# A change to a kernel

A Trainium2 kernel in raw Bass. Each change is traced through the code before it is run; then its result is given, and at the end why.

## The inputs

From the reference program:

~~~python
kernel_name = 'mk_gnn_resnorm_d4_gnn_r32_36c5e9'
~~~

The reference program's inputs, by name, type and shape:

~~~text
x: float32 [3125, 16]
src: int32 [103125]
dst: int32 [103125]
edge_attr_16: float32 [103125, 16]
edge_attr_6: float32 [103125, 6]
L0_gnn_W_msg: float32 [16, 256]
L0_gnn_b_msg: float32 [256]
L0_gnn_W_attn: float32 [16, 256]
L0_gnn_b_attn: float32 [256]
L1_gnn_kW1: float32 [6, 128]
L1_gnn_kb1: float32 [128]
L1_gnn_kW2: float32 [128, 128]
L1_gnn_kb2: float32 [128]
L1_gnn_kW3: float32 [128, 256]
L1_gnn_kb3: float32 [256]
L1_gnn_root_W: float32 [4, 16, 16]
L1_gnn_root_b: float32 [4, 16]
L2_gnn_eps1: float32 []
L2_gnn_w1a: float32 [16, 16]
L2_gnn_b1a: float32 [16]
L2_gnn_w1b: float32 [16, 16]
L2_gnn_b1b: float32 [16]
L2_gnn_eps2: float32 []
L2_gnn_w2a: float32 [16, 16]
L2_gnn_b2a: float32 [16]
L2_gnn_w2b: float32 [16, 16]
L2_gnn_b2b: float32 [16]
L3_gnn_W1: float32 [6, 64]
L3_gnn_b1: float32 [64]
L3_gnn_W2: float32 [64, 256]
L3_gnn_b2: float32 [256]
L3_gnn_bias: float32 [16]
L3_gnn_gamma: float32 [16]
L3_gnn_beta: float32 [16]
~~~

## The kernel

This version passes the check below. Parts that the changes do not touch are left out, as marked.

~~~python
import concourse.bass as bass
from concourse import mybir
from contextlib import ExitStack
N = 3125
E = 103125
F = 16
P = 128
HI = -(-N // P)
NF = HI * F
NPAD = HI * P
CH = 512
TPC = CH // P
C = 4 * (-(-E // (4 * CH)))
T = C * TPC
EP = C * CH
W = F * F
HALF = W // 2
KD = 128
EH = 64
D16, D6 = 16, 6
DEPTH = 4
LN_EPS = 1e-5
# ... lines 23 to 33 stand in the diff
            if c >= lag:
                stage(c - lag, (c - lag) % 4, (c - lag) // 4)
    with eng.Fori(0, (C - lead) // 4) as i:
        for j in range(4):
            for stage, lag in stages:
                at = lead + j - lag
                stage(i * 4 + at, at % 4, i + at // 4)
    for c in range(C, C + max(lag for _, lag in stages)):
        for stage, lag in stages:
            if c - lag < C:
                stage(c - lag, (c - lag) % 4, (c - lag) // 4)
def turn(b, r):
# ... lines 46 to 60 stand in the diff
        def sb(name, shape, dt=f32):
            return ctx.enter_context(nc.sbuf_tensor(name, shape, dt))
        def sem(name):
            return ctx.enter_context(nc.semaphore(name))
# ... lines 65 to 80 stand in the diff
        kw1_sb = sb("kw1_sb", [D6 + 1, KD])
        kw2_sb = sb("kw2_sb", [P, KD])
        kb2_sb = sb("kb2_sb", [P, 1])
        kw3_sb = sb("kw3_sb", [P, W])
        l3w1_sb = sb("l3w1_sb", [D6 + 1, EH])
# ... lines 86 to 88 left out
        xn = sb("xn", [P, CH])
        nodes = sb("nodes", [P, CH])
# ... lines 91 to 93 left out
        st = sb("st", [P, 6, HI])
        fs = sb("fs", [P, 4, F])
        inv_deg = sb("inv_deg", [P, HI])
        inv_deg1 = sb("inv_deg1", [P, HI])
# ... lines 98 to 113 stand in the diff
        e1 = [area(6), area(7)]
        dd = [area(8), area(9)]
        rel = [area(10), area(11)]
        aa, bb = [area(12), area(13)], [area(14), area(15)]
# ... lines 118 to 142 stand in the diff
        edges_loaded = sem("edges_loaded")
        consts_made = sem("consts_made")
        start_made = sem("start_made")
        start_stored = sem("start_stored")
        setup_chain = sem("setup_chain")
# ... lines 148 to 156 stand in the diff
        a_xe, a_x, a_xr = sem("a_xe_ready"), sem("a_x_ready"), sem("a_xr_ready")
        a_wa, a_wm = sem("a_wa_ready"), sem("a_wm_ready")
        a_e2, a_e1, a_m, a_u = sem("a_e2_ready"), sem("a_e1_ready"), sem("a_m_ready"), sem("a_u_ready")
        a_carry, a_d = sem("a_carry_ready"), sem("a_d_ready")
        a_rel, a_ab = sem("a_rel_ready"), sem("a_ab_ready")
        a_be, a_q = sem("a_be_ready"), sem("a_q_ready")
        a_t, a_rows = sem("a_transposed"), sem("a_rows_ready")
        a_end = sem("a_end_index_ready")
        a_sent = sems("a_sums_sent", 2)
        sums_loaded = sem("sums_loaded")
        m6_loaded = sems("m6_loaded", 2)
        n_h1ps, n_h1, n_h2ps, n_h2 = sem("n_h1ps"), sem("n_h1"), sem("n_h2ps"), sem("n_h2")
        n_stored = sems("n_h2_stored", 2)
        hb_loaded = sems("hb_loaded", 2)
# ... lines 171 to 177 stand in the diff
        act_in, act_out = sem("act_in"), sem("act_out")
        node_chain = sem("node_chain")
        nodes_ready = sem("nodes_ready")
        table_stored = sem("table_stored")
        out_stored = sem("out_stored")
        N_LOADS = 14
        block = ctx.enter_context(nc.Block())
# ... lines 185 to 191 stand in the diff
            sp.dma_start(kb2_sb[:, :], kb2).then_inc(loaded, 16)
            sp.dma_start(con[:, :], consts).then_inc(loaded, 16)
            sp.dma_start(kw3_sb[:, :], kw3).then_inc(loaded, 16)
            sp.dma_start(kb3_f, kb3.partition_broadcast(P)).then_inc(loaded, 16)
            sp.dma_start(wa_sb[:, :], w_attn).then_inc(loaded, 16)
            sp.dma_start(wm_sb[:, :], w_msg).then_inc(loaded, 16)
            sp.dma_start(l3w1_sb[:, :], l3w1).then_inc(loaded, 16)
# ... lines 199 to 201 left out
            sp.dma_start(eps_sb[:, :], eps).then_inc(loaded, 16)
            sp.wait_ge(consts_made, 1)
# ... lines 204 to 214 stand in the diff
                if started(c, 2):
                    sp.wait_ge(a_e1, c - 1)
                sp.dma_start(e16[q], ef16[:, bass.ds(c * CH, CH)]).then_inc(a_e16[q], 16)
# ... lines 218 to 224 left out
            for p in range(1, PHASES):
# ... lines 226 to 228 left out
                def load_m6(c, b, r, p=p):
# ... lines 230 to 232 left out
                    sp.dma_start(m6[q], ef6[:, bass.ds(c * CH, CH)]).then_inc(m6_loaded[q], 16)
                def store_h2(c, b, r):
                    sp.wait_ge(n_h2, c + 1)
                    sp.dma_start(h2_d[bass.ds(c, 1), :, :].rearrange("o p n -> (o p) n"), hb[b % 2]).then_inc(n_stored[b % 2], 16)
                def load_hidden(c, b, r, p=p):
# ... lines 238 to 251 stand in the diff
            sp.dma_start(out[(HI - 1) * P:N, :], nodes[0:N - (HI - 1) * P, (HI - 1) * F:NF]).then_inc(out_stored, 16)
# ... lines 253 to 273 stand in the diff
                            xg[:, b, k * F:(k + 1) * F], None, tables[p],
                            bass.IndirectOffsetOnAxis(ap=idx[:, b, k:k + 1], axis=0)).then_inc(xg_loaded[b], 16)
                def send_sums(c, b, r):
                    q = b % 2
                    if started(c, 2):
                        pool.wait_ge(a_sent[q], turn(b, r) * (16 * TPC))
                    pool.nop(nofuse=True)
                    g.tensor_copy(idx_end[:, q, :], end_row[:, bass.ds(c * TPC, TPC)]).then_inc(a_end, 1)
                    pool.wait_ge(a_end, c + 1)
                    pool.wait_ge(a_rows, c * TPC + TPC)
# ... lines 284 to 296 stand in the diff
            def expand(c, b, r):
                act.wait_ge(xg_loaded[b], (r + 1) * (16 * TPC))
# ... lines 299 to 320 left out
                s.activation(aa[q], rel[1], ACT.Exp, scale=-1.0).then_inc(a_ab, 1)
            def copy_rows(c, b, r):
# ... lines 323 to 331 stand in the diff
                nonlocal n_copy
                n_copy += 1
                act.wait_ge(zt_ready, n_copy)
                s.copy(zt_sb[:, :], ps_t).then_inc(zt_copied, 1)
            def fn(dst_ap, src_ap, func):
# ... lines 337 to 339 left out
                s.activation(dst_ap, src_ap, func).then_inc(act_out, 1)
            fn(st[:, 3, :], st[:, 2, :], ACT.Sqrt)
            def gelu1(c, b, r):
# ... lines 343 to 362 stand in the diff
            fn(st[:, 3, :], st[:, 2, :], ACT.Sqrt)
            act.wait_ge(nodes_ready, L3)
# ... lines 365 to 377 stand in the diff
                q = b % 2
# ... lines 379 to 381 left out
                for h in range(2):
                    for k in range(TPC):
                        last = te.transpose(ps_x[:, h * CH + k * P:h * CH + (k + 1) * P],
# ... lines 385 to 394 left out
                for h in range(2):
                    last = te.matmul(ps_wm[:, h * CH:(h + 1) * CH], wm_sb[:, h * HALF:(h + 1) * HALF], e16[q], start=True, stop=True)
                last.then_inc(a_wm, 1)
            def rows(c, b, r):
                pe.wait_ge(a_q, c + 1)
                for k in range(TPC):
                    if started(c, 1) or k >= 2:
                        pe.wait_ge(a_rows, c * TPC + k - 1)
                    for n, part in enumerate((ss[b % 2], qq[b % 2])):
                        for h in range(2):
                            last = te.transpose(ps_rows[k % 2][:, n * W + h * HALF:n * W + (h + 1) * HALF],
# ... lines 406 to 424 stand in the diff
                n_dense += 1
                pe.wait_ge(z_ready, n_dense)
                for q in range(4):
                    last = te.transpose(ps_t[:, q * P:(q + 1) * P], nodes[:, q * P:(q + 1) * P], ident)
                last.then_inc(zt_ready, 1)
                pe.wait_ge(zt_copied, n_dense)
                for q in range(4):
                    last = te.matmul(ps_o[:, q * P:(q + 1) * P], zt_sb[:, q * P:(q + 1) * P], nw[:, wi, :], start=True, stop=True)
# ... lines 433 to 444 stand in the diff
                        pe.wait_ge(n_h2, c)
                    te.matmul(ps_h2, kw2_sb[:, :], h1[b % 2], start=True, stop=True).then_inc(n_h2ps, 1)
                def weights(c, b, r, p=p):
# ... lines 448 to 451 left out
                    pe.wait_ge(w_free, c + (p - 1) * C + 1)
                    for k in range(TPC):
                        o = ps_w[b % 2][:, k * W:(k + 1) * W]
                        te.matmul(o, hb[b % 2][:, k * P:(k + 1) * P], kw3_sb[:, :], start=True, stop=False)
                        last = te.matmul(o, ones_rows[:, :], kb3_rows[:, :], start=False, stop=True)
# ... lines 457 to 465 stand in the diff
                    for k in range(TPC):
# ... lines 467 to 482 stand in the diff
                    dense(W_1A)
# ... lines 484 to 492 left out
        def _(dve):
# ... lines 494 to 496 left out
                def done(op, wait=True):
                    n[0] += 1
                    op.then_inc(chain, 1)
                    if wait:
                        dve.wait_ge(chain, base + n[0])
# ... lines 502 to 514 left out
            done(v.tensor_tensor(kb3_r, kb3_r, kb3_m, ALU.subtract))
            for row, part in ((0, kb3_h), (32, kb3_m), (64, kb3_r)):
# ... lines 517 to 534 stand in the diff
                dve.wait_ge(a_wa, c + 1)
# ... lines 536 to 538 left out
                v.tensor_tensor(e2, ps_wa, xr[q], ALU.mult).then_inc(a_e2, 1)
# ... lines 540 to 543 left out
                for h in range(2):
                    last = v.tensor_tensor_scan(mm[:, h, 1:CH + 1], neg[q], e2[:, h * CH:(h + 1) * CH],
# ... lines 546 to 557 left out
            def sums(c, b, r):
# ... lines 559 to 565 left out
                for dst_ap, src_ap in ((ss, bb[q]), (qq, be)):
                    for h in range(2):
                        at = slice(h * CH, (h + 1) * CH)
                        before = dst_ap[1 - q][:, (h + 1) * CH - 1:(h + 1) * CH] if started(c, 1) else 0.0
                        last = v.tensor_tensor_scan(dst_ap[q][:, at], aa[q][:, at], src_ap[:, at], before, ALU.mult, ALU.add)
# ... lines 571 to 576 left out
            def blocks(ap):
                return ap.rearrange("p (h f) -> p h f", f=F)
            def over_f(ap):
                return ap.unsqueeze(2).broadcast_to([P, HI, F])
# ... lines 581 to 587 stand in the diff
                dve.sem_inc(act_in, 1)
# ... lines 589 to 609 left out
            done(v.tensor_tensor(num, num, den, ALU.mult))
# ... lines 611 to 618 stand in the diff
                    for q in range(2):
# ... lines 620 to 657 stand in the diff
                    done(v.tensor_tensor(inv_deg[:, :], st[:, 1, :], inv_deg1[:, :], ALU.mult))
                if p < L2:
# ... lines 660 to 712 left out
def kernel(**inputs):
# ... lines 714 to 727 left out
    src = np.zeros(EP, np.int32)
    src[:E] = a['src']
    dst = np.full(EP, NPAD, np.int32)
    dst[:E] = a['dst']
    nxt = np.full(EP, -1, np.int32)
# ... lines 733 to 738 stand in the diff
        for q in range(P // F):
            node_w[q * F:(q + 1) * F, n, q * F:(q + 1) * F] = m
    rows = list(a['L1_gnn_root_b']) + [a[f'L2_gnn_{k}'] for k in ('b1a', 'b1b', 'b2a', 'b2b')] + \
        [a[f'L3_gnn_{k}'] for k in ('bias', 'gamma', 'beta')]
    node_b = np.ascontiguousarray(np.broadcast_to(np.stack(rows), (P, NBR, F)))
    eps = np.ascontiguousarray(np.broadcast_to(np.stack([a['L2_gnn_eps1'], a['L2_gnn_eps2']]), (P, 2)))
# ... lines 745 to 755 stand in the diff
        'kw1': with_bias(a['L1_gnn_kW1'], a['L1_gnn_kb1']),
        'kw2': a['L1_gnn_kW2'], 'kb2': a['L1_gnn_kb2'].reshape(KD, 1),
# ... lines 758 to 772 left out
~~~

## The check

Each version is built for the chip and then run in the instruction-level simulator with its race detector on. The run must end, and the outputs must be finite and agree with the reference within bounds. A version can fail by a data race, a semaphore race, a deadlock, NaN or inf, wrong values, a read of memory that it has not written, or a refusal by the build. The simulator fills memory that was never written with NaN and refuses most reads of bytes that still belong to an earlier tile.

## Change 1, to the kernel above

~~~diff
--- before.py
+++ after.py
@@ -23,11 +23,29 @@
 BN_EPS = 1e-5
 NEG = -3.0e38
 FAR = 1 << 20
+CB = C // 2
+LT = 2 * TPC
+SW = 2 * W + 1
+GROUP = 8
+NG = CH // (GROUP * F)
 PHASES = 1 + DEPTH + 2 + 1
 L0, L1, L2, L3 = 0, 1, 1 + DEPTH, 3 + DEPTH
 W_ROOT, W_1A, W_1B, W_2A, W_2B, NWM = 0, 4, 5, 6, 7, 8
 B_ROOT, B_1A, B_1B, B_2A, B_2B, B_BIAS, B_GAMMA, B_BETA, NBR = 0, 4, 5, 6, 7, 8, 9, 10, 11
-K_ID, K_IOTA, K_SEL, K_VALID, NK = 0, P, 2 * P, 2 * P + F, 2 * P + F + HI
+K_ID, K_IOTA, K_VALID, K_KEY, NK = 0, P, 2 * P, 2 * P + HI, 2 * P + HI + CH // (8 * F)
+def by_pe(p):
+    if p == L0:
+        return ()
+    return (1, 3) if p in (L2, L2 + 1) else (3,)
+def fetched(p, b):
+    return sum(C // 4 for q in range(p) if b not in by_pe(q))
+GB = [0] * PHASES
+KB = [[0, 0] for _ in range(PHASES)]
+for _p in range(1, PHASES):
+    GB[_p] = GB[_p - 1] + len(by_pe(_p - 1)) * (C // 4)
+    KB[_p] = [KB[_p - 1][_q] + (C // 4) * sum(_b // 2 == _q for _b in by_pe(_p - 1)) for _q in range(2)]
+def nth(bs, b, r):
+    return r * len(bs) + bs.index(b)
 def pipeline(eng, stages, lead=4):
     for c in range(lead):
         for stage, lag in stages:
@@ -46,15 +64,18 @@
     return r * 2 + b // 2
 def started(c, n):
     return not isinstance(c, int) or c >= n
-def gnn_resnorm(nc, x, src_t, dst_t, dst_next_t, dst_row, dst_prev_row, ef16, ef6, w_attn, w_msg,
+def gnn_resnorm(nc, x, src_t, dst_t, dst_next_t, dst_row, dst_prev_row, src_row, dst_last, dst_after, edge_no, ef16, ef6, w_attn, w_msg,
                 kw1, kw2, kb2, kw3, kb3, l3w1, l3w2, node_w, node_b, eps, consts, out):
-    f32, bf16, i32 = mybir.dt.float32, mybir.dt.bfloat16, mybir.dt.int32
+    f32, bf16, f16, i32 = mybir.dt.float32, mybir.dt.bfloat16, mybir.dt.float16, mybir.dt.int32
     ALU, ACT, X = mybir.AluOpType, mybir.ActivationFunctionType, mybir.AxisListType.X
     v, s, g, te = nc.vector, nc.scalar, nc.gpsimd, nc.tensor
     tables = [x] + [nc.dram_tensor(f"node_table_{p}", (NPAD, F), f32, kind="Internal").ap()
                     for p in range(1, PHASES)]
     start_d = nc.dram_tensor("start_mask", (EP,), f32, kind="Internal").ap()
-    sums_d = nc.dram_tensor("softmax_sums", (NPAD, 2 * W), f32, kind="Internal").ap()
+    sums_d = nc.dram_tensor("softmax_sums", (NPAD, SW), f32, kind="Internal").ap()
+    dst_d = nc.dram_tensor("dst_half", (EP,), f16, kind="Internal").ap()
+    key_d = nc.dram_tensor("src_key", (EP,), f16, kind="Internal").ap()
+    y_d = {w: nc.dram_tensor(f"tile_sums_{w}", (EP + 1, w), f32, kind="Internal").ap() for w in (F, F + 1)}
     h2_d = nc.dram_tensor("edge_hidden", (C, P, CH), f32, kind="Internal").ap()
     ctx = ExitStack()
     with ctx:
@@ -65,16 +86,16 @@
         def sems(name, n):
             return [sem(f"{name}_{k}") for k in range(n)]
         src_sb = sb("src_sb", [P, T], i32)
-        dlo = sb("dlo", [P, T])
-        dhi = sb("dhi", [P, T])
+        dcol = sb("dcol", [P, T])
         end_row = sb("end_row", [P, T], i32)
+        last_row = sb("last_row", [P, HI], i32)
         con = sb("con", [P, NK])
         ident, iota = con[:, K_ID:K_ID + P], con[:, K_IOTA:K_IOTA + P]
-        sel, valid = con[:, K_SEL:K_SEL + F], con[:, K_VALID:K_VALID + HI]
+        valid, key_of = con[:, K_VALID:K_VALID + HI], con[:, K_KEY:K_KEY + NG]
         nw = sb("nw", [P, NWM, P])
         nb = sb("nb", [P, NBR, F])
         eps_sb = sb("eps_sb", [P, 2])
-        zer = sb("zer", [P, CH])
+        zer = sb("zer", [P, SW])
         ones = sb("ones", [P, P])
         wa_sb = sb("wa_sb", [D16 + 1, W])
         wm_sb = sb("wm_sb", [D16 + 1, W])
@@ -98,16 +119,19 @@
         idx = sb("idx", [P, 4, TPC], i32)
         idx_end = sb("idx_end", [P, 2, TPC], i32)
         xg = sb("xg", [P, 4, TPC * F])
-        msg = sb("msg", [P, TPC, F])
+        msg = sb("msg", [P, 2, TPC, F + 1])
+        last_sb = sb("last_sb", [CB, 2, LT], i32)
         arena = sb("arena", [P, 30 * 2 * CH])
         def area(k, n=2 * CH):
             return arena[:, k * 2 * CH:k * 2 * CH + n]
         def halves(k, rows=P):
             return [arena[0:rows, k * 2 * CH + q * CH:k * 2 * CH + (q + 1) * CH] for q in range(2)]
-        dst_i, nxt_i, row_i, prv_i, tmp_i = (area(k, T).bitcast(i32) for k in range(5))
-        start, end_f = area(5, T), area(6, T)
-        kb3_f, kb3_r = area(7, W), area(8, W)
-        kb3_h, kb3_m = (area(k, W // 2).bitcast(bf16) for k in (9, 10))
+        dst_i, nxt_i, row_i, prv_i, tmp_i, src_i = (area(k, T).bitcast(i32) for k in range(6))
+        start, end_f = area(6, T), area(7, T)
+        drow_h = area(8, T // 2).bitcast(f16)
+        kb3_f, kb3_r = area(9, W), area(10, W)
+        kb3_h, kb3_m = (area(k, W // 2).bitcast(bf16) for k in (11, 12))
+        key_h = area(13, T // 2).bitcast(f16)
         e16, neg = halves(0, D16 + 1), halves(1)
         xr = [area(2), area(3)]
         e2, u = area(4), area(5)
@@ -118,25 +142,39 @@
         be = area(16)
         ss, qq = [area(17), area(18)], [area(19), area(20)]
         xe = [area(21), area(22)]
-        rows_sq = [[halves(23 + 2 * q + k // 2)[k % 2] for k in range(TPC)] for q in range(2)]
-        mm = arena[:, 27 * 2 * CH:27 * 2 * CH + 2 * (CH + 1)].rearrange("p (h n) -> p h n", h=2)
-        sq = arena[:, 0:HI * 2 * W].rearrange("p (h c) -> p h c", h=HI)
-        ohi = arena[:, 15 * 1024:15 * 1024 + T * HI // 2].bitcast(bf16).rearrange("p (t h) -> p t h", h=HI)
+        rows_sq = arena[:, 23 * 1024:23 * 1024 + 2 * TPC * SW].rearrange("p (q k c) -> p q k c", q=2, k=TPC)
+        mm = arena[:, 28 * 1024:28 * 1024 + 2 * (CH + 1)].rearrange("p (h n) -> p h n", h=2)
+        e_no = area(29, T)
+        sq = arena[:, 0:HI * SW].rearrange("p (h c) -> p h c", h=HI)
         hb = halves(0)
         prod = area(1)
         m6 = halves(2, D6 + 1)
         h1 = halves(3)
         h3 = halves(4, EH + 1)
-        oh = [halves(5)[q].rearrange("p (k n) -> p k n", k=TPC) for q in range(2)]
-        mv = [arena[:, (6 + 2 * q) * 1024:(6 + 2 * q) * 1024 + TPC * (NF + HI)].rearrange("p (k n) -> p k n", k=TPC)
-              for q in range(2)]
+        same = [h.rearrange("p (k n) -> p k n", k=TPC) for h in halves(5)]
+        drow = [area(k, CH).bitcast(f16) for k in (6, 7)]
+        keys = [arena[:, (8 + q) * 1024:(8 + q) * 1024 + CH // 2].bitcast(f16) for q in range(2)]
+        hot = area(10).bitcast(bf16).rearrange("p (g n) -> p g n", g=NG)
+        picked = area(11, CH)
+        ysum = [h[:, 0:TPC * (F + 1)] for h in halves(12)]
+        xs = [arena[:, 13 * 1024 + k * CH // 2:13 * 1024 + (k + 1) * CH // 2].bitcast(bf16) for k in range(3)]
+        xs_r = area(14, CH)
+        yg, agg = (h[:, 0:HI * (F + 1)] for h in halves(15))
+        lrow = arena[0:CB, 16 * 1024:16 * 1024 + LT * (F + 1)]
+        lmv = arena[0:CB, 17 * 1024:17 * 1024 + LT * HI * (F + 1)]
+        sel8 = arena[:, 21 * 1024:21 * 1024 + T * GROUP // 2].bitcast(bf16).rearrange("p (t h) -> p t h", h=GROUP)
+        l_lo = arena[0:CB, 25 * 1024:25 * 1024 + LT * P].rearrange("p (t n) -> p t n", t=LT)
+        l_hi = arena[0:CB, 26 * 1024:26 * 1024 + LT * HI].rearrange("p (t h) -> p t h", t=LT)
+        l_f = arena[0:CB, 26 * 1024 + 512:26 * 1024 + 512 + 4 * LT].rearrange("p (n t) -> p n t", n=4)
+        l_i = arena[0:CB, 26 * 1024 + 600:26 * 1024 + 600 + LT].bitcast(i32)
+        s_i, s_f = area(27, T).bitcast(i32), area(28, T)
         psum = ctx.enter_context(nc.psum_tensor("psum", [P, 8 * CH], f32))
         def bank(k, n=CH):
             return psum[:, k * CH:k * CH + n]
         ps_x, ps_wa, ps_wm = bank(0, 2 * CH), bank(2, 2 * CH), bank(4, 2 * CH)
         ps_rows = [bank(6), bank(7)]
         ps_w = [bank(0, 2 * CH), bank(2, 2 * CH)]
-        ps_h1, ps_h2 = [bank(4), bank(5)], bank(6)
+        ps_h1, ps_h2, ps_g, ps_y = bank(4), bank(5), bank(6), bank(7, TPC * (F + 1))
         ps_t, ps_o = bank(4), bank(5)
         ps_agg = bank(7)
         loaded = sem("loaded")
@@ -148,9 +186,15 @@
         setup_done = sem("setup_done")
         idx_ready = sem("idx_ready")
         xg_loaded = sems("xg_loaded", 4)
-        mv_ready = sem("mv_ready")
-        mv_free = sem("mv_free")
-        agg_ready = sem("agg_ready")
+        drow_loaded, key_loaded = sems("drow_loaded", 2), sems("key_loaded", 2)
+        xs_ready = sem("xs_ready")
+        hot_ready, picks_ready, picked_ready, pick_done = sem("hot_ready"), sem("picks_ready"), sem("picked_ready"), sem("pick_done")
+        msg_ready = sem("msg_ready")
+        y_ready, y_copied = sem("y_ready"), sem("y_copied")
+        y_stored = sems("y_stored", 2)
+        zero_rows_stored = sem("zero_rows_stored")
+        last_loaded, lmv_ready = sem("last_loaded"), sem("lmv_ready")
+        yg_loaded, agg_ready = sem("yg_loaded"), sem("agg_ready")
         sums_zeroed = sem("sums_zeroed")
         a_e16 = sems("a_e16_loaded", 2)
         a_neg = sems("a_neg_loaded", 2)
@@ -171,7 +215,6 @@
         h3ps_ready, h3_ready = sem("h3ps_ready"), sem("h3_ready")
         w_ready = sem("w_ready")
         w_free = sem("w_free")
-        m_sum = sem("message_ready")
         bias_rows = sem("bias_rows")
         z_ready, zt_ready, zt_copied, dense_ready = sem("z_ready"), sem("zt_ready"), sem("zt_copied"), sem("dense_ready")
         col_in, col_out = sem("col_in"), sem("col_out")
@@ -185,7 +228,8 @@
         @block.sync
         def _(sp):
             for dst_ap, src_ap in ((dst_i, dst_t), (nxt_i, dst_next_t), (row_i, dst_row),
-                                   (prv_i, dst_prev_row), (src_sb[:, :], src_t)):
+                                   (prv_i, dst_prev_row), (src_sb[:, :], src_t), (src_i, src_row),
+                                   (last_sb[:, 0, :], dst_last), (last_sb[:, 1, :], dst_after), (e_no, edge_no)):
                 sp.dma_start(dst_ap, src_ap).then_inc(edges_loaded, 16)
             sp.dma_start(kw1_sb[:, :], kw1).then_inc(loaded, 16)
             sp.dma_start(kw2_sb[:, :], kw2).then_inc(loaded, 16)
@@ -204,11 +248,14 @@
             sp.dma_start(xn[:, 0:(HI - 1) * F].rearrange("p (h f) -> p h f", f=F),
                          x[0:(HI - 1) * P, :].rearrange("(h p) f -> p h f", p=P)).then_inc(loaded, 16)
             sp.dma_start(xn[0:N - (HI - 1) * P, (HI - 1) * F:NF], x[(HI - 1) * P:N, :]).then_inc(loaded, 16)
-            sp.wait_ge(start_made, 1)
-            sp.dma_start(start_d.rearrange("(p t) -> p t", p=P), start).then_inc(start_stored, 16)
+            sp.wait_ge(start_made, 3)
+            for dst_ap, src_ap in ((start_d, start), (dst_d, drow_h), (key_d, key_h)):
+                sp.dma_start(dst_ap.rearrange("(p t) -> p t", p=P), src_ap).then_inc(start_stored, 16)
             sp.wait_ge(setup_chain, 2)
             sp.dma_start(sums_d.rearrange("(h p) c -> p h c", p=P),
-                         zer[:, :].unsqueeze(1).broadcast_to([P, HI, CH])).then_inc(sums_zeroed, 16)
+                         zer[:, :].unsqueeze(1).broadcast_to([P, HI, SW])).then_inc(sums_zeroed, 16)
+            for w in (F, F + 1):
+                sp.dma_start(y_d[w][EP:EP + 1, :], zer[0:1, 0:w]).then_inc(zero_rows_stored, 16)
             sp.wait_ge(setup_done, 1)
             def load_l0(c, b, r):
                 q = b % 2
@@ -238,14 +285,42 @@
                     sp.wait_ge(w_free, c + (p - 1) * C + 1)
                     sp.dma_start(hb[b % 2], h2_d[bass.ds(c, 1), :, :].rearrange("o p n -> (o p) n"))\
                       .then_inc(hb_loaded[b % 2], 16)
+                def load_rows(c, b, r, p=p):
+                    idx_c, q = c + (p - 1) * C, b // 2
+                    if b % 2 == 0:
+                        if started(c, 4):
+                            sp.wait_ge(msg_ready, idx_c - 2)
+                            sp.nop(nofuse=True)
+                        sp.dma_start(drow[q], dst_d[bass.ds(c * CH, 2 * CH)].partition_broadcast(P)).then_inc(drow_loaded[q], 16)
+                    if b in by_pe(p):
+                        if started(c, 4):
+                            sp.wait_ge(hot_ready, nth(by_pe(p), b, r) + GB[p] + 1 - len(by_pe(p)))
+                            sp.nop(nofuse=True)
+                        sp.dma_start(keys[q], key_d[bass.ds(c * CH, CH)].partition_broadcast(P)).then_inc(key_loaded[q], 16)
+                def store_y(c, b, r, p=p):
+                    sp.wait_ge(y_copied, c + (p - 1) * C + 1)
+                    w = F + 1 if p == 1 else F
+                    sp.dma_start(y_d[w][bass.ds(c * CH, CH), :].rearrange("(p k) f -> p (k f)", k=TPC),
+                                 ysum[b % 2][:, 0:TPC * w]).then_inc(y_stored[b % 2], 16)
                 if p == 1:
-                    pipeline(sp, [(load_m6, 0), (store_h2, 3)])
+                    stages = [(load_m6, 0), (load_rows, 0), (store_h2, 3), (store_y, 3)]
+                elif p < L2:
+                    stages = [(load_hidden, 0), (load_rows, 0), (store_y, 3)]
+                elif p < L3:
+                    stages = [(load_rows, 0), (store_y, 3)]
+                else:
+                    stages = [(load_m6, 0), (load_rows, 0), (store_y, 3)]
+                pipeline(sp, stages)
+                if p == 1:
                     for q in range(2):
                         sp.wait_ge(n_stored[q], 16 * (C // 2))
-                elif p < L2:
-                    pipeline(sp, [(load_hidden, 0)])
-                elif p == L3:
-                    pipeline(sp, [(load_m6, 0)])
+                for q in range(2):
+                    sp.wait_ge(y_stored[q], 16 * (C // 2) * p)
+                w = F + 1 if p == 1 else F
+                lasts = y_d[w][0:EP, :].rearrange("(n p r) f -> p n r f", n=2, r=CH)[:, :, CH - TPC:CH, :]
+                for n in range(2):
+                    sp.dma_start(lrow[:, n * TPC * w:(n + 1) * TPC * w],
+                                 lasts[:, n, :, :].rearrange("p r f -> p (r f)")).then_inc(last_loaded, 16)
             sp.wait_ge(nodes_ready, PHASES)
             sp.dma_start(out[0:(HI - 1) * P, :].rearrange("(h p) f -> p h f", p=P),
                          nodes[:, 0:(HI - 1) * F].rearrange("p (h f) -> p h f", f=F)).then_inc(out_stored, 16)
@@ -253,21 +328,24 @@
             sp.wait_ge(out_stored, 32)
         @block.gpsimd
         def _(pool):
-            pool.wait_ge(edges_loaded, 16 * 5)
+            pool.wait_ge(edges_loaded, 16 * 9)
             pool.wait_ge(setup_done, 1)
             for p in range(PHASES):
                 if p:
                     pool.wait_ge(table_stored, 16 * p)
-                def gather(c, b, r, p=p):
+                mine = tuple(b for b in range(4) if b not in by_pe(p))
+                def gather(c, b, r, p=p, mine=mine):
+                    if b not in mine:
+                        return
                     if p == L0 and started(c, 4):
                         pool.wait_ge(a_xe, c - 3)
                     elif p in (L2, L2 + 1) and started(c, 4):
-                        pool.wait_ge(mv_ready, c + (p - 1) * C - 3)
+                        pool.wait_ge(y_ready, c + (p - 1) * C - 3)
                     elif started(c, 4):
                         pool.wait_ge(w_free, c + (p - 1 if p < L2 else DEPTH) * C - 1)
                     pool.nop(nofuse=True)
                     g.tensor_copy(idx[:, b, :], src_sb[:, bass.ds(c * TPC, TPC)]).then_inc(idx_ready, 1)
-                    pool.wait_ge(idx_ready, c + p * C + 1)
+                    pool.wait_ge(idx_ready, nth(mine, b, r) + sum(fetched(p, k) for k in range(4)) + 1)
                     pool.nop(nofuse=True)
                     for k in range(TPC):
                         pool.indirect_dma_start(
@@ -284,13 +362,22 @@
                     pool.nop(nofuse=True)
                     for k in range(TPC):
                         pool.indirect_dma_start(
-                            sums_d, bass.IndirectOffsetOnAxis(ap=idx_end[:, q, k:k + 1], axis=0), rows_sq[q][k], None,
+                            sums_d, bass.IndirectOffsetOnAxis(ap=idx_end[:, q, k:k + 1], axis=0), rows_sq[:, q, k, :], None,
                             bounds_check=NPAD - 1, oob_is_err=False).then_inc(a_sent[q], 16)
                 if p == L0:
                     pool.wait_ge(sums_zeroed, 16)
                     pipeline(pool, [(gather, 0), (send_sums, 5)], lead=8)
                 else:
                     pipeline(pool, [(gather, 0)])
+                    for q in range(2):
+                        pool.wait_ge(y_stored[q], 16 * (C // 2) * p)
+                    pool.wait_ge(zero_rows_stored, 32)
+                    pool.wait_ge(nodes_ready, 1)
+                    w = F + 1 if p == 1 else F
+                    for h in range(HI):
+                        pool.indirect_dma_start(
+                            yg[:, h * w:(h + 1) * w], None, y_d[w],
+                            bass.IndirectOffsetOnAxis(ap=last_row[:, h:h + 1], axis=0)).then_inc(yg_loaded, 16)
         @block.scalar
         def _(act):
             act.wait_ge(loaded, 16 * (N_LOADS + 1))
@@ -323,9 +410,10 @@
                 q = b % 2
                 if started(c, 2):
                     act.wait_ge(a_sent[q], turn(b, r) * (16 * TPC))
+                s.copy(rows_sq[:, q, :, 2 * W:SW], e_no[:, bass.ds(c * TPC, TPC)].unsqueeze(2))
                 for k in range(TPC):
                     act.wait_ge(a_t, c * TPC + k + 1)
-                    s.copy(rows_sq[q][k], ps_rows[k % 2]).then_inc(a_rows, 1)
+                    s.copy(rows_sq[:, q, k, 0:2 * W], ps_rows[k % 2]).then_inc(a_rows, 1)
             pipeline(act, [(expand, 0), (copy_x, 1), (exps, 2), (copy_rows, 3)], lead=8)
             n_copy = n_fn = 0
             def copy_zt():
@@ -343,20 +431,31 @@
                 act.wait_ge(n_h1ps, c + 1)
                 if started(c, 2):
                     act.wait_ge(n_h2ps, c - 1)
-                s.activation(h1[b % 2], ps_h1[b % 2], ACT.Gelu_apprx_tanh).then_inc(n_h1, 1)
+                s.activation(h1[b % 2], ps_h1, ACT.Gelu_apprx_tanh).then_inc(n_h1, 1)
             def gelu2(c, b, r):
                 act.wait_ge(n_h2ps, c + 1)
                 if started(c, 2):
                     act.wait_ge(n_stored[b % 2], turn(b, r) * 16)
                     act.wait_ge(w_free, c + 1)
                 s.activation(hb[b % 2], ps_h2, ACT.Gelu_apprx_tanh, bias=kb2_sb[:, 0:1]).then_inc(n_h2, 1)
-            act.wait_ge(nodes_ready, 1)
-            pipeline(act, [(gelu1, 0), (gelu2, 1)])
+            def copy_y(p):
+                def copy(c, b, r):
+                    q, w = b % 2, F + 1 if p == 1 else F
+                    act.wait_ge(y_ready, c + (p - 1) * C + 1)
+                    if started(c, 2):
+                        act.wait_ge(y_stored[q], (turn(b, r) + (p - 1) * (C // 2)) * 16)
+                    s.copy(ysum[q][:, 0:TPC * w], ps_y[:, 0:TPC * w]).then_inc(y_copied, 1)
+                return copy
             for i in range(DEPTH):
+                act.wait_ge(nodes_ready, i + 1)
+                pipeline(act, [(gelu1, 0), (gelu2, 1), (copy_y(1), 3)] if i == 0 else [(copy_y(i + 1), 0)])
                 copy_zt()
                 fn(nodes[:, 0:NF], t1[:, 0:NF], ACT.Gelu_apprx_tanh)
             fn(st[:, 3, :], st[:, 2, :], ACT.Sqrt)
-            for i in range(4):
+            for p in (L2, L2 + 1):
+                act.wait_ge(nodes_ready, p)
+                pipeline(act, [(copy_y(p), 0)])
+                copy_zt()
                 copy_zt()
             fn(t2[:, 0:NF], t1[:, 0:NF], ACT.Exp)
             fn(st[:, 3, :], st[:, 2, :], ACT.Ln)
@@ -365,13 +464,12 @@
             def relu3(c, b, r):
                 act.wait_ge(h3ps_ready, c + 1)
                 act.wait_ge(w_free, c + DEPTH * C + 1)
-                s.activation(h3[b % 2][0:EH, :], ps_h1[b % 2][0:EH, :], ACT.Relu).then_inc(h3_ready, 1)
-            pipeline(act, [(relu3, 0)])
+                s.activation(h3[b % 2][0:EH, :], ps_h1[0:EH, :], ACT.Relu).then_inc(h3_ready, 1)
+            pipeline(act, [(relu3, 0), (copy_y(L3), 2)])
             fn(fs[:, 3, :], fs[:, 2, :], ACT.Sqrt)
             fn(st[:, 3, :], st[:, 2, :], ACT.Sqrt)
         @block.tensor
         def _(pe):
-            pe.sem_inc(mv_free, 2)
             pe.wait_ge(loaded, 16 * (N_LOADS + 1))
             pe.wait_ge(consts_made, 2)
             def project(c, b, r):
@@ -406,19 +504,6 @@
                                                 part[:, h * CH + k * P:h * CH + (k + 1) * P], ident)
                     last.then_inc(a_t, 1)
             pipeline(pe, [(project, 0), (rows, 2)])
-            def zero_agg():
-                te.matmul(ps_agg[:, 0:NF + HI], ones[:, :], zer[:, 0:NF + HI], start=True, stop=False, skip_group_check=True)
-            def scatter_of(p, cols):
-                def scatter(c, b, r):
-                    pe.wait_ge(mv_ready, c + (p - 1) * C + 1)
-                    for k in range(TPC):
-                        last = te.matmul(ps_agg[:, 0:cols], oh[b % 2][:, k, :], mv[b % 2][:, k, 0:cols],
-                                         start=False, stop=False, skip_group_check=True)
-                    last.then_inc(mv_free, 1)
-                return scatter
-            def end_agg(p):
-                te.matmul(ps_agg[:, 0:NF + HI], ones[:, :], zer[:, 0:NF + HI], start=False, stop=True,
-                          skip_group_check=True).then_inc(agg_ready, 1)
             n_dense = 0
             def dense(wi):
                 nonlocal n_dense
@@ -433,12 +518,38 @@
                 last.then_inc(dense_ready, 1)
             for p in range(1, PHASES):
                 pe.wait_ge(nodes_ready, p)
-                zero_agg()
+                def gather_of(p):
+                    def gather(c, b, r):
+                        if b not in by_pe(p):
+                            return
+                        n = nth(by_pe(p), b, r) + GB[p]
+                        pe.wait_ge(hot_ready, n + 1)
+                        if started(c, 4) or nth(by_pe(p), b, 0) > 0:
+                            pe.wait_ge(picked_ready, n)
+                        for k in range(TPC):
+                            for j in range(NG):
+                                for part in range(3):
+                                    last = te.matmul(ps_g[:, k * P:(k + 1) * P], hot[:, j, k * P:(k + 1) * P],
+                                                     xs[part][:, j * P:(j + 1) * P],
+                                                     start=(j == 0 and part == 0), stop=(j == NG - 1 and part == 2))
+                        last.then_inc(picks_ready, 1)
+                    return gather
+                def tile_sums(c, b, r, p=p):
+                    w = F + 1 if p == 1 else F
+                    pe.wait_ge(msg_ready, c + (p - 1) * C + 1)
+                    if p in (L2, L2 + 1) and b not in by_pe(p):
+                        pe.wait_ge(xg_loaded[b], (r + 1) * (16 * TPC) + fetched(p, b) * 16 * TPC)
+                    if started(c, 1):
+                        pe.wait_ge(y_copied, c + (p - 1) * C)
+                    for k in range(TPC):
+                        sent = xg[:, b, k * F:(k + 1) * F] if p in (L2, L2 + 1) else msg[:, b % 2, k, 0:w]
+                        last = te.matmul(ps_y[:, k * w:(k + 1) * w], same[b % 2][:, k, :], sent, start=True, stop=True)
+                    last.then_inc(y_ready, 1)
                 def first(c, b, r):
                     pe.wait_ge(m6_loaded[b % 2], turn(b, r) * 16 + 16)
-                    if started(c, 2):
-                        pe.wait_ge(n_h1, c - 1)
-                    te.matmul(ps_h1[b % 2], kw1_sb[:, :], m6[b % 2], start=True, stop=True).then_inc(n_h1ps, 1)
+                    if started(c, 1):
+                        pe.wait_ge(n_h1, c)
+                    te.matmul(ps_h1, kw1_sb[:, :], m6[b % 2], start=True, stop=True).then_inc(n_h1ps, 1)
                 def second(c, b, r):
                     pe.wait_ge(n_h1, c + 1)
                     if started(c, 1):
@@ -457,9 +568,9 @@
                     last.then_inc(w_ready, 1)
                 def hidden3(c, b, r):
                     pe.wait_ge(m6_loaded[b % 2], (turn(b, r) + C // 2 + 1) * 16)
-                    if started(c, 2):
-                        pe.wait_ge(h3_ready, c - 1)
-                    te.matmul(ps_h1[b % 2][0:EH, :], l3w1_sb[:, :], m6[b % 2], start=True, stop=True).then_inc(h3ps_ready, 1)
+                    if started(c, 1):
+                        pe.wait_ge(h3_ready, c)
+                    te.matmul(ps_h1[0:EH, :], l3w1_sb[:, :], m6[b % 2], start=True, stop=True).then_inc(h3ps_ready, 1)
                 def weights3(c, b, r):
                     pe.wait_ge(h3_ready, c + 1)
                     pe.wait_ge(w_free, c + DEPTH * C + 1)
@@ -467,16 +578,22 @@
                         last = te.matmul(ps_w[b % 2][:, k * W:(k + 1) * W], h3[b % 2][:, k * P:(k + 1) * P], l3w2_sb[:, :],
                                          start=True, stop=True)
                     last.then_inc(w_ready, 1)
+                pe.wait_ge(xs_ready, p)
                 if p == 1:
-                    pipeline(pe, [(first, 0), (second, 1), (weights, 2), (scatter_of(p, NF + HI), 3)])
+                    pipeline(pe, [(gather_of(p), 0), (first, 0), (second, 1), (weights, 2), (tile_sums, 3)])
                 elif p < L2:
-                    pipeline(pe, [(weights, 0), (scatter_of(p, NF), 1)])
+                    pipeline(pe, [(gather_of(p), 0), (weights, 1), (tile_sums, 2)])
                 elif p < L3:
-                    pipeline(pe, [(scatter_of(p, NF), 0)])
+                    pipeline(pe, [(gather_of(p), 0), (tile_sums, 2)])
                 else:
                     pe.wait_ge(bias_rows, 1)
-                    pipeline(pe, [(hidden3, 0), (weights3, 1), (scatter_of(p, NF), 2)])
-                end_agg(p)
+                    pipeline(pe, [(gather_of(p), 0), (hidden3, 0), (weights3, 1), (tile_sums, 2)])
+                w = F + 1 if p == 1 else F
+                pe.wait_ge(lmv_ready, p)
+                for t in range(LT):
+                    last = te.matmul(ps_agg[:, 0:HI * w], l_lo[:, t, :], lmv[:, t * HI * w:(t + 1) * HI * w],
+                                     start=(t == 0), stop=(t == LT - 1))
+                last.then_inc(agg_ready, 1)
                 if p < L2:
                     dense(W_ROOT + p - 1)
                 elif p == L2:
@@ -517,18 +634,20 @@
                 done(v.tensor_copy(kb3_rows[row:row + 1, :], part[row:row + 1, :]))
                 done(v.memset(ones_rows[row:row + 1, :], 1.0))
             dve.sem_inc(consts_made, 1)
-            dve.wait_ge(edges_loaded, 16 * 5)
+            dve.wait_ge(edges_loaded, 16 * 9)
             done(v.tensor_tensor(start, row_i, prv_i, ALU.not_equal))
             v.tensor_scalar(start, start, NEG, None, ALU.mult).then_inc(start_made, 1)
+            v.tensor_scalar(drow_h, row_i, -2048.0, None, ALU.add).then_inc(start_made, 1)
+            done(v.tensor_scalar(tmp_i, src_i, 10, 7, ALU.arith_shift_right, ALU.logical_shift_left))
+            done(v.tensor_scalar(src_i, src_i, P - 1, None, ALU.bitwise_and))
+            v.tensor_tensor(key_h, tmp_i, src_i, ALU.add).then_inc(start_made, 1)
             done(v.tensor_tensor(end_f, dst_i, nxt_i, ALU.not_equal))
             done(v.tensor_scalar(end_f, end_f, -float(FAR), float(FAR), ALU.mult, ALU.add))
             done(v.tensor_tensor(end_row[:, :], end_f, dst_i, ALU.add))
-            done(v.tensor_scalar(tmp_i, dst_i, 7, None, ALU.arith_shift_right))
-            done(v.tensor_copy(dhi[:, :], tmp_i))
-            done(v.tensor_scalar(tmp_i, dst_i, P - 1, None, ALU.bitwise_and))
-            done(v.tensor_copy(dlo[:, :], tmp_i))
+            done(v.tensor_scalar(dcol[:, :], dst_i, -2048.0, None, ALU.add))
+            done(v.memset(msg[:, :, :, :], 1.0))
             done(v.memset(mm[:, :, 0:1], 0.0))
-            dve.wait_ge(start_stored, 16)
+            dve.wait_ge(start_stored, 48)
             dve.sem_inc(setup_done, 1)
             def front(c, b, r):
                 q = b % 2
@@ -581,7 +700,7 @@
             def over_h(ap):
                 return ap.unsqueeze(1).broadcast_to([P, HI, F])
             N1, N2, ND = blocks(t1[:, 0:NF]), blocks(t2[:, 0:NF]), blocks(nodes[:, 0:NF])
-            XN, AGG, DENSE = blocks(xn[:, 0:NF]), blocks(ps_agg[:, 0:NF]), blocks(ps_o[:, 0:NF])
+            XN, DENSE = blocks(xn[:, 0:NF]), blocks(ps_o[:, 0:NF])
             def function():
                 nonlocal n_fn
                 n_fn += 1
@@ -611,8 +730,24 @@
             done(v.tensor_reduce(N2, num.rearrange("p h (i o) -> p h o i", i=F), X, ALU.add))
             done(v.tensor_tensor(N1, N2, XN, ALU.add))
             layernorm()
-            done(v.tensor_tensor(ohi, iota[:, 0:HI].unsqueeze(1).broadcast_to([P, T, HI]),
-                                 dhi[:, :].unsqueeze(2).broadcast_to([P, T, HI]), ALU.is_equal))
+            e_of = sq[:, :, 2 * W:SW].rearrange("p h o -> p (h o)")
+            done(v.tensor_scalar(st[:, 0, :], e_of, 0.0, float(EP + 1), ALU.is_equal, ALU.mult))
+            done(v.tensor_scalar(st[:, 1, :], e_of, -1.0, None, ALU.add))
+            done(v.tensor_tensor(last_row[:, :], st[:, 0, :], st[:, 1, :], ALU.add))
+            done(v.tensor_scalar(s_i, src_sb[:, :], 7, GROUP - 1, ALU.logical_shift_right, ALU.bitwise_and))
+            done(v.tensor_copy(s_f, s_i))
+            done(v.tensor_tensor(sel8, iota[:, 0:GROUP].unsqueeze(1).broadcast_to([P, T, GROUP]),
+                                 s_f.unsqueeze(2).broadcast_to([P, T, GROUP]), ALU.is_equal))
+            iota_l = iota[0:CB, :].unsqueeze(1).broadcast_to([CB, LT, P])
+            done(v.tensor_tensor(l_f[:, 0, :], last_sb[:, 0, :], last_sb[:, 1, :], ALU.is_equal))
+            done(v.tensor_scalar(l_i, last_sb[:, 0, :], P - 1, None, ALU.bitwise_and))
+            done(v.tensor_copy(l_f[:, 1, :], l_i))
+            done(v.tensor_scalar(l_i, last_sb[:, 0, :], 7, None, ALU.logical_shift_right))
+            done(v.tensor_scalar(l_f[:, 2, :], l_i, 1.0, None, ALU.add))
+            done(v.tensor_tensor(l_f[:, 3, :], l_f[:, 2, :], l_f[:, 0, :], ALU.mult))
+            done(v.tensor_scalar(l_f[:, 2, :], l_f[:, 3, :], -1.0, None, ALU.add))
+            done(v.tensor_tensor(l_lo, iota_l, l_f[:, 1, :].unsqueeze(2).broadcast_to([CB, LT, P]), ALU.is_equal))
+            done(v.tensor_tensor(l_hi, iota_l[:, :, 0:HI], l_f[:, 2, :].unsqueeze(2).broadcast_to([CB, LT, HI]), ALU.is_equal))
             dve.sem_inc(nodes_ready, 1)
             for p in range(1, PHASES):
                 if p == L3:
@@ -620,38 +755,78 @@
                         done(v.memset(h3[q][EH:EH + 1, :], 1.0))
                     dve.sem_inc(bias_rows, 1)
                 wp = p - 1 if p < L2 else DEPTH
+                done(v.tensor_copy(xs[0], nodes[:, :]))
+                done(v.tensor_tensor(xs_r, nodes[:, :], xs[0], ALU.subtract))
+                done(v.tensor_copy(xs[1], xs_r))
+                done(v.tensor_tensor(xs[2], xs_r, xs[1], ALU.subtract))
+                dve.sem_inc(xs_ready, 1)
+                def hots(c, b, r, p=p):
+                    if b not in by_pe(p):
+                        return
+                    q, n = b // 2, nth(by_pe(p), b, r) + GB[p]
+                    dve.wait_ge(key_loaded[q], (r + KB[p][q] + 1) * 16)
+                    if started(c, 4) or nth(by_pe(p), b, 0) > 0:
+                        dve.wait_ge(picks_ready, n)
+                    for j in range(NG):
+                        last = v.tensor_scalar(hot[:, j, :], keys[q], key_of[:, j:j + 1], None, ALU.is_equal)
+                    last.then_inc(hot_ready, 1)
                 def message(c, b, r, p=p, wp=wp):
-                    q = b % 2
-                    dve.wait_ge(xg_loaded[b], (r + p * (C // 4) + 1) * (16 * TPC))
+                    q, at = b % 2, c + (p - 1) * C
+                    plain = p in (L2, L2 + 1)
                     x_rows = xg[:, b, :].rearrange("p (k f) -> p k f", f=F)
-                    if p not in (L2, L2 + 1):
-                        dve.wait_ge(w_ready, c + wp * C + 1)
-                        v.tensor_tensor(prod.rearrange("p (k i o) -> p k i o", i=F, o=F),
-                                        ps_w[q].rearrange("p (k i o) -> p k i o", i=F, o=F),
-                                        x_rows.unsqueeze(3).broadcast_to([P, TPC, F, F]), ALU.mult).then_inc(w_free, 1)
-                    dve.wait_ge(mv_free, c + (p - 1) * C + 1)
-                    v.tensor_tensor(oh[q], iota.unsqueeze(1).broadcast_to([P, TPC, P]),
-                                    dlo[:, bass.ds(c * TPC, TPC)].unsqueeze(2).broadcast_to([P, TPC, P]), ALU.is_equal)
-                    hot = ohi[:, bass.ds(c * TPC, TPC), :]
-                    if p == 1:
-                        v.tensor_copy(mv[q][:, :, NF:NF + HI], hot)
-                    if p in (L2, L2 + 1):
-                        sent = x_rows
-                    else:
-                        dve.wait_ge(w_free, c + wp * C + 3)
-                        if started(c, 1):
-                            dve.wait_ge(mv_ready, c + (p - 1) * C)
-                        v.tensor_reduce(msg[:, :, :], prod.rearrange("p (k i o) -> p k o i", i=F, o=F), X, ALU.add)\
-                         .then_inc(m_sum, 1)
-                        dve.wait_ge(m_sum, c + wp * C + 1)
-                        sent = msg[:, :, :]
-                    v.tensor_tensor(mv[q][:, :, 0:NF].rearrange("p k (h f) -> p k h f", f=F),
-                                    sent.unsqueeze(2).broadcast_to([P, TPC, HI, F]),
-                                    hot.unsqueeze(3).broadcast_to([P, TPC, HI, F]), ALU.mult).then_inc(mv_ready, 1)
-                pipeline(dve, [(message, 0)])
+                    if b in by_pe(p):
+                        n = nth(by_pe(p), b, r) + GB[p]
+                        dve.wait_ge(picks_ready, n + 1)
+                        if started(c, 4) or nth(by_pe(p), b, 0) > 0:
+                            dve.wait_ge(pick_done, n)
+                        if plain and started(c, 4):
+                            dve.wait_ge(y_ready, at - 3)
+                        pk = picked.rearrange("p (k h f) -> p k h f", k=TPC, f=F)
+                        v.tensor_tensor(pk, ps_g.rearrange("p (k h f) -> p k h f", k=TPC, f=F),
+                                        sel8[:, bass.ds(c * TPC, TPC), :].unsqueeze(3).broadcast_to([P, TPC, GROUP, F]),
+                                        ALU.mult).then_inc(picked_ready, 1)
+                    elif not plain:
+                        dve.wait_ge(xg_loaded[b], (r + 1) * (16 * TPC) + fetched(p, b) * 16 * TPC)
+                    if started(c, 2):
+                        dve.wait_ge(y_ready, at - 1)
+                    dve.wait_ge(drow_loaded[b // 2], (r + (p - 1) * (C // 4) + 1) * 16)
+                    def compare():
+                        for k in range(TPC):
+                            o = q * CH + k * P
+                            last = v.tensor_scalar(same[q][:, k, :], drow[b // 2][:, o:o + P],
+                                                   dcol[:, bass.ds(c * TPC + k, 1)], None, ALU.is_equal)
+                        return last
+                    if b in by_pe(p):
+                        dve.wait_ge(picked_ready, n + 1)
+                        v.tensor_reduce(x_rows, pk.rearrange("p k h f -> p k f h"), X, ALU.add).then_inc(pick_done, 1)
+                        if plain:
+                            dve.wait_ge(pick_done, n + 1)
+                    if plain:
+                        compare().then_inc(msg_ready, 1)
+                        return
+                    if b in by_pe(p):
+                        dve.wait_ge(pick_done, n + 1)
+                    dve.wait_ge(w_ready, c + wp * C + 1)
+                    v.tensor_tensor(prod.rearrange("p (k i o) -> p k i o", i=F, o=F),
+                                    ps_w[q].rearrange("p (k i o) -> p k i o", i=F, o=F),
+                                    x_rows.unsqueeze(3).broadcast_to([P, TPC, F, F]), ALU.mult).then_inc(w_free, 1)
+                    compare()
+                    dve.wait_ge(w_free, c + wp * C + 3)
+                    v.tensor_reduce(msg[:, q, :, 0:F], prod.rearrange("p (k i o) -> p k o i", i=F, o=F), X, ALU.add)\
+                     .then_inc(msg_ready, 1)
+                    dve.wait_ge(msg_ready, at + 1)
+                pipeline(dve, [(hots, 0), (message, 2 if p == 1 else 1)])
+                w = F + 1 if p == 1 else F
+                dve.wait_ge(last_loaded, 32 * p)
+                v.tensor_tensor(lmv[:, 0:LT * HI * w].rearrange("p (t h f) -> p t h f", t=LT, f=w),
+                                lrow[:, 0:LT * w].rearrange("p (t f) -> p t f", f=w).unsqueeze(2).broadcast_to([CB, LT, HI, w]),
+                                l_hi.unsqueeze(3).broadcast_to([CB, LT, HI, w]), ALU.mult).then_inc(lmv_ready, 1)
                 dve.wait_ge(agg_ready, p)
+                dve.wait_ge(yg_loaded, 16 * HI * p)
+                done(v.tensor_tensor(agg[:, 0:HI * w], yg[:, 0:HI * w], ps_agg[:, 0:HI * w], ALU.add))
+                AGG = agg[:, 0:HI * w].rearrange("p (h f) -> p h f", f=w)[:, :, 0:F]
                 if p == 1:
-                    deg = ps_agg[:, NF:NF + HI]
+                    deg = agg[:, 0:HI * w].rearrange("p (h f) -> p h f", f=w)[:, :, F:w].rearrange("p h o -> p (h o)")
                     done(v.tensor_scalar(st[:, 0, :], deg, 1.0, None, ALU.max))
                     done(v.reciprocal(inv_deg1[:, :], st[:, 0, :]))
                     done(v.tensor_scalar(st[:, 1, :], deg, 0.0, None, ALU.is_gt))
@@ -733,6 +908,9 @@
     nxt[:-1] = dst[1:]
     prv = np.full(EP, -1, np.int32)
     prv[1:] = dst[:-1]
+    rows_of = np.arange(1, EP + 1, dtype=np.float32).reshape(C, P, TPC)
+    edge_no = np.ascontiguousarray(rows_of.transpose(1, 0, 2).reshape(P, T))
+    by_chunk = np.stack([dst[P - 1::P], nxt[P - 1::P]]).reshape(2, 2, CB, TPC).transpose(0, 2, 1, 3).reshape(2, CB, LT)
     mats = list(a['L1_gnn_root_W']) + [a[f'L2_gnn_{k}'] for k in ('w1a', 'w1b', 'w2a', 'w2b')]
     node_w = np.zeros((P, NWM, P), np.float32)
     for n, m in enumerate(mats):
@@ -745,11 +923,12 @@
     consts = np.zeros((P, NK), np.float32)
     consts[:, K_ID:K_ID + P] = np.eye(P)
     consts[:, K_IOTA:K_IOTA + P] = np.arange(P)
-    consts[np.arange(P), K_SEL + np.arange(P) % F] = 1.0
+    consts[:, K_KEY:K_KEY + NG] = np.arange(P)[:, None] + P * np.arange(NG)[None, :]
     consts[:, K_VALID:K_VALID + HI] = (np.arange(HI)[None, :] * P + np.arange(P)[:, None]) < N
     data = {
         'x': a['x'], 'src_t': tiles(src), 'dst_t': tiles(dst), 'dst_next_t': tiles(nxt),
-        'dst_row': dst.reshape(P, T), 'dst_prev_row': prv.reshape(P, T),
+        'dst_row': dst.reshape(P, T), 'dst_prev_row': prv.reshape(P, T), 'src_row': src.reshape(P, T),
+        'dst_last': by_chunk[0], 'dst_after': by_chunk[1], 'edge_no': edge_no,
         'ef16': padded(a['edge_attr_16']), 'ef6': padded(a['edge_attr_6']),
         'w_attn': with_bias(a['L0_gnn_W_attn'], a['L0_gnn_b_attn']),
         'w_msg': with_bias(a['L0_gnn_W_msg'], a['L0_gnn_b_msg']),
~~~

### Trace

1. The diff, in order.
   - Constants: CB, LT, SW = 513, GROUP = 8, NG = 4, K_KEY, and the helpers by_pe, fetched, GB, KB, nth.
   - DRAM: sums_d widened to SW; dst_d, key_d, y_d added.
   - SBUF: dlo and dhi become dcol; last_row, last_sb, wider zer and msg.
   - Arena: start, end_f and kb3 parts shifted; src_i and key_h are new; rows_sq is one block from 23·1024; mm moves from 27·1024 to 28·1024; e_no is new at area 29; the message-phase areas are new.
   - PSUM: ps_h1 single in bank 4, ps_h2 bank 5, ps_g bank 6, ps_y bank 7.
   - Semaphores: mv_* and m_sum removed; hot, picks, y, last and lmv added.
   - SP: nine edge loads, three start stores, zero rows, load_rows, store_y, last-row loads.
   - Pool: gather skips the PE's chunks; rows_sq slices are sent; yg is gathered by last_row.
   - ACT: an e_no copy in copy_rows; copy_y. PE: gather_of, tile_sums, the lmv matmul. DVE: setup, hots, message, agg.
   - Host: src_row, edge_no, dst_last, key constants.

2. Sizes. ceil(103125/2048) = 51, so C = 204, T = 816, EP = 104448, CB = 102, LT = 8, HI = 25. The arena keeps 30·1024 fp32 columns. sq takes 25·513 = 12825 columns and ends before area 13. lmv takes at most 8·25·17 = 3400 from 17·1024, ending below 21·1024. sel8 takes 816·8/2 = 3264 from 21·1024, ending at 24·1024+192. l_lo fills area 25. Message-phase areas do not collide.

3. L0 areas that moved. rows_sq takes 2·4·513 = 4104 columns, from 23552 to 27656, eight past the start of area 27, which holds nothing else in L0. mm takes 2·(CH+1) = 1026 columns from 28672, ending at 29698. `e_no = area(29, T)` begins at 29·1024 = 29696. Does mm end before e_no? No: columns 29696 and 29697 belong to both. In mm's view, h = 1 starts at 513, so n = 511 and 512 sit at offsets 1024 and 1025, which are e_no columns 0 and 1.

4. Are those columns really written? `v.tensor_tensor_scan(mm[:, h, 1:CH+1], neg[q], e2[:, h * CH:(h + 1) * CH],` runs for h = 0 and 1 and covers n = 1..512, so each chunk's h = 1 scan writes both. The memset `mm[:, :, 0:1]` touches only offsets 0 and 513. Before the change mm ended two columns into area 28, where no printed view lay.

5. Who reads e_no 0 and 1? `s.copy(rows_sq[:, q, :, 2 * W:SW], e_no[:, bass.ds(c * TPC, TPC)].unsqueeze(2))` at c = 0 reads columns 0..3. Chunk 1 reads 4..7 and chunk 203 reads 812..815, so only chunk 0 meets the overlap. The DMA write of e_no is ordered ahead of the scans: DVE waits `edges_loaded, 16 * 9`. ACT inherits it through the xg gathers, which Pool issues after the same wait.

6. Is ACT's read at chunk 0 ordered against the scans? ACT's pipeline is expand lag 0, copy_x 1, exps 2, copy_rows 3. At step 3 ACT issues expand(3), copy_x(2), exps(1), copy_rows(0). exps consumes dd, which DVE forms after its scan, so scans 0 and 1 should come before the read. They have then already replaced two edge numbers with running score maxima. For scan 2, its input from copy_x(2) precedes exps(1) and copy_rows(0) on ACT. The e_no copy increments nothing itself; the next signal is a_rows, after `act.wait_ge(a_t, c * TPC + k + 1)`. No printed DVE wait in front(2) is on a_rows: the printed one is `dve.wait_ge(a_wa, c + 1)`. An indirect path runs through PE, whose rows(0) waits on a_rows for k ≥ 2, and would reach DVE when ss and qq are reused at sums(2), which comes after front(2). Thus scan 2 writes bytes that ACT's copy may be reading, with nothing printed between them. Some DVE waits are left out (lines 536-538, 546-565), so this rests on the printed lines. The Trainium skill's overview states that engines run in parallel and order only through semaphores.

7. What follows from the lost values? Tiles 0 and 1 of chunk 0 hold 256 edges. At a segment end there, a score goes out as the last column of sums_d. DVE then forms `st[:, 1, :]` as e_of − 1 and writes last_row as int32. With a score in place of an edge number, the row of y_d is wrong and may be negative; Pool's yg gather passes no `bounds_check` argument. So there would also be a wrong row or an access out of bounds, but only in phase 1, after the whole of L0.

8. Is anything earlier refused or stuck? `tensor_scalar(tmp_i, src_i, 10, 7, ALU.arith_shift_right, ALU.logical_shift_left)` keeps both ops in raw bits. key is at most 3·128+127 = 511 and dst − 2048 lies within −2048..1152, both exact in f16. start_made reaches 3 with three increments and start_stored 48 with three DMAs. SBUF shrinks by dropping one [P, T] tensor, against small growth in msg, last_sb and zer.

9. Message-phase counts. For p = 1, by_pe is (3,): load_rows at r = 1 waits hot_ready ≥ 1+0+1−1 = 1, the previous use of keys[1]. For p = 5, by_pe is (1, 3): b = 1 at round r waits 2r+GB−1, which covers hots number 2(r−1) for that key slot. tile_sums waits y_copied c+(p−1)C before reusing bank 7, and ps_agg waits lmv_ready, which follows last_loaded, y_stored and so the last y_copied. These close.

10. Weighing. The certain fault is the two-column overlap of mm and e_no. It is met first in L0 as an unordered write by DVE scan 2 against ACT's chunk-0 read, which the race detector should report. The wrong row index or out-of-bounds gather would come later, and finite wrong values are the alternative if a left-out wait orders scan 2. The forecast is failure by a data race.

Verdict before the run: it fails with a data race (chance of passing: 4 in 100).

### Result

The version failed with a data race.

~~~text
RaceCondition: Single-core race (core 0)
WRITE(arena) without proper synchronization with prior op READ(arena) which is Activation instruction #16, but this WRITE is only synchronized with Activation instructions through #11.
Prior Instruction I-3146 : ACT TensorCopy out=[dt.float32@arena_set+24064:[[30720, 128], [513, 4]]] in=[dt.float32@arena_set+29696:[[30720, 128], [1, 4]]] 
Current Instruction I-6643 : DVE TensorScalarPtr out=[dt.float32@arena_set+29186:[[30720, 128], [1, 512]]] in=[dt.float32@arena_set+1024:[[30720, 128], [1, 512]], dt.float32@arena_set+29185:[[30720, 128], [1, 1]], dt.float32@arena_set+4608:[[30720, 128], [1, 512]]] op0=AluOpType.add reverse0=False op1=AluOpType.max reverse1=False apply_transpose=False is_tensor_scalar_addr=False is_scalar_tensor_tensor=True is_tensor_tensor_scan=True negate_second_output=False  update:S[a_m_ready]++1
~~~

## Trying a fix

Steps 3 to 6 found this fault. The earlier READ is ACT's e_no copy, input at 29696, 4 columns. The WRITE is DVE's h = 1 scan, 512 columns from 29186, ending at 29698, so it covers two of them. DVE is synchronized only through Activation #11, before read #16.

~~~diff
--- before.py
+++ after.py
@@ -145,5 +145,5 @@
         rows_sq = arena[:, 23 * 1024:23 * 1024 + 2 * TPC * SW].rearrange("p (q k c) -> p q k c", q=2, k=TPC)
         mm = arena[:, 28 * 1024:28 * 1024 + 2 * (CH + 1)].rearrange("p (h n) -> p h n", h=2)
-        e_no = area(29, T)
+        e_no = arena[:, 29 * 1024 + 8:29 * 1024 + 8 + T]
         sq = arena[:, 0:HI * SW].rearrange("p (h c) -> p h c", h=HI)
         hb = halves(0)
~~~

With e_no at columns 29704 to 30520, mm ends six columns below it and the arena's 30720 columns still hold it. No other printed view reaches there, and the DMA and ACT both use the same name, so the edge numbers survive. The risk is a second fault in the large message-phase rewrite, which this early race hid; its printed counts seem to close, but many lines are left out. Chance of passing: 72 in 100.

The patched version passed the check.

The run confirms that with `e_no` clear of `mm` the race is gone and the values agree; the patched version was not run on a chip. The patch cures the fault: the two views share no bytes, and no wait is added. It gives up nothing of the change, only eight of the spare columns behind `e_no`. The second fault that the forecast feared did not show.

## Why change 1 failed

The rule that decides the case comes from the message: a write must be synchronized with an earlier read of the same bytes by another engine. Before the change no printed view stood behind the end of `mm`, so its two spilled columns met nothing. The chunk is likely 2: the scan's `neg` input is slot 0, hence an even chunk.

A chip is harmed too (not run). The Trainium skill says that engines run in parallel and are ordered only by semaphores. Apart from timing, earlier scans likely overwrite edge numbers 0 and 1 of each partition before the copy, and these feed `last_row`.

The trace in hindsight. Step 3 decided it, and the run with `e_no` moved bears it out.

Step 7 is too narrow in "but only in phase 1": the `yg` gather stands in the `else` branch, so `last_row` is used in phases 1 to 7. The loss of the edge numbers is absent from the patched version, because `mm` no longer reaches `e_no`.

Step 6 rested partly on left-out DVE waits and on where `dd` is formed. The first result settles that no wait ordered the scan after the copy.

To carry over. When a change packs hand-placed views into one arena, compute each view's last column, including odd sizes such as 2·(CH+1), against the start of every view alive at the same time. A spill that was harmless before can become a fault once a view that is alive at the same time is placed behind it.
